# A change to a kernel

A Trainium2 kernel in raw Bass. Each change is traced through the code before it is run; then its result is given, and at the end why.

## The kernel

This version passes the check below. Parts that the changes do not touch are left out, as marked.

~~~python
import concourse.bass as bass
import numpy as np
from concourse import mybir
from contextlib import ExitStack
F32 = mybir.dt.float32
BF16 = mybir.dt.bfloat16
I32 = mybir.dt.int32
U32 = mybir.dt.uint32
ALU = mybir.AluOpType
ACT = mybir.ActivationFunctionType
AX = mybir.AxisListType
P = 128
B, S, D = 8, 256, 128
N = 64
HEADS = 16
HD = D // HEADS
TOPK = 32
E_N = 8
F = 512
FC = F // P
TILES = B * S // P
PAIRS = HEADS // 2
VW = 2 * HD + 2
# ... lines 24 to 27 left out
HALF = TOPK // 2
DROPPED = P * HEADS * (N - TOPK)
REMOVED = P * 2 * HEADS * 8
EPS = 1e-5
# ... lines 32 to 37 stand in the diff
WW = 2 * F + FC + D
C_ID, C_HM, C_IOTA = 0, 128, 144
C_EDGE = C_IOTA + E_N
# ... lines 41 to 51 stand in the diff
        def sb(name, shape, dt=F32):
            return ctx.enter_context(nc.sbuf_tensor(name, shape, dt))
        def ps(name, shape):
            return ctx.enter_context(nc.psum_tensor(name, shape, F32))
        def sem(name):
            return ctx.enter_context(nc.semaphore(name))
        x_all = sb("x_all", [P, TILES, D])
        const = sb("const", [P, C_W])
        ident = const[:, C_ID:C_ID + P]
        head_mask = const[:, C_HM:C_HM + HEADS]
        iota8 = const[:, C_IOTA:C_IOTA + E_N]
        edges = const[:, C_EDGE:C_EDGE + CT]
        upto_mask = const[:, C_UPTO:C_UPTO + E_N * E_N]
        unit_no = const[:, C_UNIT:C_UNIT + UNITS]
# ... lines 66 to 83 left out
        tg = sb("tg", [P, 2])
# ... lines 85 to 97 left out
        ranks = sb("ranks", [P, 2 * HEADS, HALF])
        cross = sb("cross", [P, HEADS, HALF])
        limit = sb("limit", [P, HEADS])
# ... lines 101 to 111 left out
        rden = sb("rden", [P, HEADS])
        cn = sb("cn", [P, D])
        c_t = sb("c_t", [P, P])
        x1_all = sb("x1_all", [P, TILES, D])
        stats2 = sb("stats2", [P, 6])
# ... lines 117 to 123 stand in the diff
        idxf = sb("idxf", [P, 1])
        dl = sb("dl", [P, 8])
        el = sb("el", [P, 8])
        esum = sb("esum", [P, 1])
        share = sb("share", [P, 1])
        share_all = sb("share_all", [P, TILES])
        chosen = sb("chosen", [P, TILES, E_N], BF16)
        before = sb("before", [P, P], BF16)
        ones_bf = sb("ones_bf", [P, P], BF16)
        full = sb("full", [P, E_N, CT])
# ... lines 134 to 147 stand in the diff
        xs_t = sb("xs_t", [P, 2, P])
        h_t = sb("h_t", [P, 2, FC, P])
        y_all = sb("y_all", [P, 2 * UNITS, D])
        y_back = x_all[:].rearrange("p (c t) d -> p c t d", c=CHUNKS)
        ps_s = ps("ps_s", [P, HEADS, N])
        ps_p = ps("ps_p", [P, PAIRS, P])
        ps_h = [ps("ps_h", [P, FC, P]), ps_s[:, 0:HEADS // 2, :].rearrange("p (c q) n -> p c (q n)", c=FC)]
# ... lines 155 to 162 stand in the diff
        ps_o = ps_att[:, 272:400]
        ps_l = ps_att[:, 400:408]
        ps_count = ps_att[0:1, 408:410]
        x_first, x_rest = sem("x_first"), sem("x_rest")
        w_q, w_kv, w_v, w_late, w_moe, consts_in = sem("w_q"), sem("w_kv"), sem("w_v"), sem("w_late"), sem("w_moe"), sem("consts_in")
# ... lines 168 to 171 left out
        xn_ready, xt_mm, xt_ready, q_mm, q_ready = sem("xn_ready"), sem("xt_mm"), sem("xt_ready"), sem("q_mm"), sem("q_ready")
        s_mm, s_ready = sem("s_mm"), sem("s_ready")
        paired, max_ready, negated = sem("paired"), sem("max_ready"), sem("negated")
        found, marked, penalised, removed = sem("found"), sem("marked"), sem("penalised"), sem("removed")
        crossed, limit_ready, drop_ready, z_ready = sem("crossed"), sem("limit_ready"), sem("drop_ready"), sem("z_ready")
        count_mm, count_read, drop_ok = sem("count_mm"), sem("count_read"), sem("drop_ok")
        drop_id_set, p_mm, pt_ready = sem("drop_id_set"), sem("p_mm"), sem("pt_ready")
# ... lines 179 to 190 stand in the diff
        xs_mm, xs_ready, h_mm, h_ready, y_mm, y_ready = (sem("xs_mm"), sem("xs_ready"), sem("h_mm"), sem("h_ready"),
                                                        sem("y_mm"), sem("y_ready"))
        out_ready, stored = sem("out_ready"), sem("stored")
        y_out = [sem(f"y_out{ch}") for ch in range(CHUNKS)]
        y_in = [[sem(f"y_in{ch}_{tt}") for tt in range(CT)] for ch in range(CHUNKS)]
        block = ctx.enter_context(nc.Block())
        class Unit:
            def __init__(self, chunk, turn, r, even=0):
                self.chunk, self.slot, self.uses = chunk, PLACES[chunk][r], turn + 1
# ... lines 200 to 206 stand in the diff
        def run(step_of, first, last):
# ... lines 208 to 214 stand in the diff
                    for k in range(k, min(a, last)):
                        peeled(k)
# ... lines 217 to 221 left out
                    k = b
                for k in range(k, last):
# ... lines 224 to 239 stand in the diff
                for r in range(TURN_FIRST, TURN_FIRST + RINGS[1]):
                    three([Unit(1, i + (r + d) // RINGS[1], (r + d) % RINGS[1], (r + d + UNITS) % 2) for d in range(3)])
            for i in range(len(last) - 2):
                three(last[i:i + 3])
            hidden(last[-1])
            out(last[-2])
# ... lines 246 to 251 stand in the diff
        def _(sp):
            sp.dma_start(x_all[:, 0:2, :], t["x"][:, 0:2, :]).then_inc(x_first, 16)
            sp.dma_start(const[:], t["const"]).then_inc(consts_in, 16)
            sp.dma_start(wq[:], t["wq"]).then_inc(w_q, 16)
            sp.dma_start(bq[:], t["bq"]).then_inc(w_q, 16)
            sp.wait_ge(k_ready, 1)
            sp.dma_start(x_all[:, 2:TILES, :], t["x"][:, 2:TILES, :]).then_inc(x_rest, 16)
            sp.wait_ge(zeros_set, 1)
# ... lines 260 to 291 stand in the diff
                with sp.Fori(0, turns) as i:
# ... lines 293 to 303 stand in the diff
                    sp.wait_ge(out_ready, ch * CT + tt + 2)
                    sp.dma_start(t["out"][:, ch * CT + tt:ch * CT + tt + 2, :], y_back[:, ch, tt:tt + 2, :]).then_inc(stored, 16)
            sp.wait_ge(stored, 16 * TILES // 2)
        @block.gpsimd
        def _(pool):
# ... lines 309 to 311 left out
            nc.gpsimd.memset(ones_col[:], 1.0).then_inc(consts_set, 1)
            nc.gpsimd.memset(ones_bf[:], 1.0).then_inc(consts_set, 1)
# ... lines 314 to 319 stand in the diff
            nc.gpsimd.memset(vb[64:128, :, :, 2 * HD + 1:VW], 1.0).then_inc(vb_zero, 1)
# ... lines 321 to 326 stand in the diff
                nc.gpsimd.tensor_scalar(r_[:, 2:3], mv_[:, 1:2], EPS, None, ALU.add).then_inc(var_sem, 1)
                pool.wait_ge(var_sem, n + 1)
# ... lines 329 to 331 left out
                nc.gpsimd.tensor_scalar(r_[:, 1:2], mv_[:, 0:1], r_[:, 0:1], -1.0, ALU.mult, ALU.mult).then_inc(r_sem, 1)
            def spread_keys(b):
# ... lines 334 to 353 stand in the diff
                pool.nop(nofuse=True)
                nc.gpsimd.tensor_tensor(rest[:, rows, :], top_mark[:, rows, :], lowest[:].unsqueeze(2).to_broadcast([P, HEADS, HN]),
                                        ALU.mult).then_inc(penalised, 1)
                pool.wait_ge(penalised, 2 * k + 1 + side)
                nc.gpsimd.tensor_tensor(rest[:, rows, :], rest[:, rows, :], pairs[:, par, rows, :], ALU.add).then_inc(removed, 1)
            def step(k, par, kk, half, units):
# ... lines 360 to 373 stand in the diff
                    for b in range(2 * kk + 3, min(2 * kk + 5, B)) if kk > -2 else (0,):
                        spread_keys(b)
                if has(kk, 0):
# ... lines 377 to 379 left out
                    nc.gpsimd.tensor_tensor(z_sb[:, par].rearrange("p j (h n) -> p (j h) n", h=2), s_sb[:, par],
                                            row_max[:, par].unsqueeze(2).to_broadcast([P, HEADS, N]),
# ... lines 382 to 391 stand in the diff
        def _(act):
            act.dma_start(wk[:], t["wk"]).then_inc(w_kv, 16)
# ... lines 394 to 407 left out
            def unit_rows(u):
                act.wait_ge(xs_mm, u.n + 1)
                act.wait_ge(h_mm, u.n + 1)
                nc.scalar.activation(xs_t[:, u.par, :], ps_xs, ACT.Copy).then_inc(xs_ready, 1)
            def unit_hidden(u):
                act.wait_ge(h_mm, u.n + 3)
                act.wait_ge(y_mm, u.n + 1)
                for c in range(FC):
                    last = nc.scalar.activation(h_t[:, u.par, c, :], ps_h[u.bank][:, c, :], ACT.Relu,
                                                bias=w_ring[:, u.slot, 2 * F + c:2 * F + c + 1])
                last.then_inc(h_ready, 1)
            def unit_out(u):
                act.wait_ge(y_mm, u.n + 3)
                nc.scalar.activation(y_all[:, bass.ds(u.n, 1), :].rearrange("p a d -> p (a d)"), ps_y[u.bank], ACT.Copy
                                     ).then_inc(y_ready, 1)
# ... lines 423 to 432 stand in the diff
                    nc.scalar.activation(xn2_t[:], ps_x2, ACT.Copy).then_inc(x2_ready, 1)
                if has(kk, -1):
# ... lines 435 to 439 left out
                if att:
                    act.wait_ge(p_mm, k)
                    if later(kk, 1, 1):
# ... lines 443 to 465 stand in the diff
                    nc.scalar.activation(k_t[:], ps_s[:, 0:8, :], ACT.Identity, bias=bk[:]).then_inc(k_ready, 1)
                if has(kk, -2):
                    act.wait_ge(xt_mm, k + 3)
                    nc.scalar.activation(xn_t[:, par, :], ps_xt, ACT.Copy).then_inc(xt_ready, 1)
                if has(kk, -2):
                    if kk == -2:
# ... lines 472 to 492 stand in the diff
                    for hh in range(2):
                        rows = slice(64 * hh, 64 * hh + 64)
                        src = ps_p[rows, :, :].rearrange("p b (j h d) -> p b j h d", h=2, d=HD)[:, :, :, hh, :]
                        nc.scalar.activation(vb[rows, :, :, hh * HD:hh * HD + HD], src, ACT.Copy).then_inc(v_ready, 1)
# ... lines 497 to 501 left out
        def _(dve):
            def find(k, par, r, side):
                src = rest[:] if r else pairs[:, par]
                for g in range(side * HEADS, side * HEADS + HEADS):
                    last = nc.vector.max(ranks[:, g, 8 * r:8 * r + 8], src[:, g, :])
# ... lines 507 to 528 left out
            def check_ties(k, par, kk):
# ... lines 530 to 534 left out
                dve.reg_load(ties, count_off[:].bitcast(I32))
                with dve.If_ne(ties, 0):
# ... lines 537 to 570 stand in the diff
                    dve.wait_ge(y_in[ch][tt], 16)
                    nc.vector.scalar_tensor_tensor(y_back[:, ch, tt, :], y_back[:, ch, tt, :], share_all[:, tile:tile + 1],
                                                   x1_all[:, tile, :], ALU.mult, ALU.add).then_inc(out_ready, 1)
            def step(k, par, kk, half, units):
                nxt = (par + 1) % 2
                sel, att, rou, fr, nx = has(kk, 0), has(kk, 1), has(kk, 2), has(kk, -2), has(kk, -1)
# ... lines 577 to 612 left out
                if rou:
                    dve.wait_ge(idxf_ready, k - 1)
                    nc.vector.tensor_scalar(chosen[:, bass.ds(k - 2, 1), :].rearrange("p a e -> p (a e)"), iota8, idxf[:],
                                            None, ALU.is_equal).then_inc(chosen_ready, 1)
                if sel:
# ... lines 618 to 625 stand in the diff
                if sel:
# ... lines 627 to 632 stand in the diff
                    if later(kk, -1, 1):
# ... lines 634 to 661 stand in the diff
                        dve.wait_ge(z_ready, k)
                    nc.vector.tensor_reduce(row_max[:, nxt], hi[:], AX.X, ALU.max).then_inc(max_ready, 1)
                if sel:
                    dve.wait_ge(limit_ready, k + 1)
# ... lines 666 to 682 left out
                if att:
                    dve.wait_ge(st2_raw, k)
                    if later(kk, 1, 1):
# ... lines 686 to 699 stand in the diff
        @block.tensor
        def _(pe):
            def unit_rows(u, fronts):
                pe.wait_ge(xs_in[u.slot], u.uses * 16)
                pe.wait_ge(xs_ready, u.n + 2)
                pe.wait_ge(q_ready, fronts)
                nc.tensor.transpose(ps_xs, xs_ring[:, u.slot, :], ident).then_inc(xs_mm, 1)
            def unit_hidden(u):
                pe.wait_ge(w_in[u.slot], u.uses * 16)
                pe.wait_ge(h_ready, u.n + 3 - u.back)
                pe.wait_ge(xs_ready, u.n + 3)
                for c in range(FC):
                    last = nc.tensor.matmul(ps_h[u.bank][:, c, :], w_ring[:, u.slot, c * P:c * P + P],
                                            xs_t[:, u.par, :], start=True, stop=True)
                last.then_inc(h_mm, 1)
            def unit_out(u):
                pe.wait_ge(y_ready, u.n + 3 - u.back)
                pe.wait_ge(h_ready, u.n + 3)
                y = ps_y[u.bank]
                for c in range(FC):
# ... lines 720 to 745 stand in the diff
                                          kb[:, bass.ds(next_batch, 1), heads, :].rearrange("p a h n -> p (a h n)"),
# ... lines 747 to 752 stand in the diff
                    if later(kk, -1, 1):
# ... lines 754 to 764 left out
                if att:
# ... lines 766 to 773 left out
                    for j in range(PAIRS):
                        nc.tensor.matmul(ps_p[:, j, :], z_sb[:, nxt, j, :], ident, start=True, stop=False, is_transpose=True)
                        last = nc.tensor.matmul(ps_p[:, j, :], drop[:, nxt, 2 * j:2 * j + 2, :].rearrange("p h n -> p (h n)"),
# ... lines 777 to 785 stand in the diff
                        pe.wait_ge(idx_ready, k - 1)
                    for j in range(PAIRS):
                        last = nc.tensor.matmul(ps_pv[:, j, :], p_t[:, j, :],
# ... lines 789 to 825 stand in the diff
                        pe.wait_ge(x1_ready, k)
# ... lines 827 to 834 stand in the diff
                    for b in range(B):
                        nc.tensor.matmul(ps_p[:, b, :], ctx_twice[:, b].rearrange("p a n -> p (a n)"), wv[:], start=True, stop=False)
                        last = nc.tensor.matmul(ps_p[:, b, :], ones_row[:], bv_row[:], start=False, stop=True)
                    last.then_inc(v_mm, 1)
            pe.sem_inc(h_mm, 2)
            pe.sem_inc(y_mm, 2)
            pe.wait_ge(w_kv, 48)
# ... lines 842 to 849 stand in the diff
    from concourse.bass_utils import run_bass_kernel_spmd
    a = {n: np.asarray(v) for n, v in inputs.items()}
    L = "L0_xattn_"
    M = "L0_ffn_"
    const = np.zeros((P, C_W), np.float32)
    const[:, C_ID:C_ID + P] = np.eye(P, dtype=np.float32)
    const[np.arange(P), C_HM + np.arange(P) // HD] = 1.0
    const[:, C_IOTA:C_IOTA + E_N] = np.arange(E_N, dtype=np.float32)
# ... lines 858 to 863 stand in the diff
        "x": a["x"].reshape(TILES, P, D).transpose(1, 0, 2),
        "const": const,
# ... lines 866 to 880 left out
    for n, v in arrays.items():
        v = np.ascontiguousarray(v)
        feed["in_" + n] = v
# ... lines 884 to 891 stand in the diff
~~~

## The check

Each version is built for the chip and then run in the instruction-level simulator with its race detector on. The run must end, and the outputs must be finite and agree with the reference within bounds. A version can fail by a data race, a semaphore race, a deadlock, NaN or inf, wrong values, a read of memory that it has not written, or a refusal by the build. The simulator fills memory that was never written with NaN and refuses most reads of bytes that still belong to an earlier tile.

## Change 1, to the kernel above

~~~diff
--- before.py
+++ after.py
@@ -32,6 +32,7 @@
 CHUNKS = 2
 CT = TILES // CHUNKS
 UNITS = CT + E_N - 1
+BLOCKS = E_N * CT + UNITS - CT
 RINGS = (4, 6)
 PLACES = (range(0, 4), range(4, 10))
 TURN_FIRST = 1
@@ -41,11 +42,10 @@
 C_UPTO = C_EDGE + CT
 C_UNIT = C_UPTO + E_N * E_N
 C_BEFORE = C_UNIT + UNITS
-C_W = C_BEFORE + P
+C_BASE = C_BEFORE + P
+C_W = C_BASE + E_N
 LOOPS = ((4, 8), (10, 14))
-PLANS, PLACED = 10, 6
 FIRST_UNITS = 10
-TILE_UNITS = 2 * (TILES - FIRST_UNITS)
 def build(nc, t):
     ctx = ExitStack()
     with ctx:
@@ -117,7 +117,6 @@
         mv2 = sb("mv2", [P, 2])
         rstd2 = sb("rstd2", [P, 3])
         xn2 = sb("xn2", [P, 2, D])
-        xn2_all = sb("xn2_all", [P, TILES, D])
         xn2_t = sb("xn2_t", [P, P])
         top8 = sb("top8", [P, 8])
         idx8 = sb("idx8", [P, 8], U32)
@@ -134,14 +133,21 @@
         n_units = sb("n_units", [P, E_N])
         upto = sb("upto", [P, E_N, E_N])
         last_unit = sb("last_unit", [P, E_N])
-        first_unit = sb("first_unit", [P, E_N])
-        place = sb("place", [P, CT, E_N])
-        place_own = sb("place_own", [P, CT, E_N])
-        slot_f = sb("slot_f", [P, CT])
-        slot = sb("slot", [P, CHUNKS, CT], U32)
+        seen = sb("seen", [P, CHUNKS, E_N], BF16)
+        base = sb("base", [1, E_N], BF16)
+        slot_terms = sb("slot_terms", [P, E_N])
+        slot_f = sb("slot_f", [P, 2])
+        slot_now = sb("slot_now", [P, 2], U32)
+        slot = sb("slot", [P, TILES])
+        back = sb("back", [P, TILES], U32)
+        moved = sb("moved", [P, E_N])
+        moved_terms = sb("moved_terms", [P, CT, E_N])
+        moved_own = sb("moved_own", [P, CT])
         past = sb("past", [1, UNITS, E_N])
-        expert_f = sb("expert_f", [1, UNITS])
-        expert = sb("expert", [1, CHUNKS, UNITS], I32)
+        past_less = sb("past_less", [1, UNITS, E_N])
+        less = sb("less", [P, E_N])
+        block_f = sb("block_f", [1, UNITS])
+        unit_block = sb("unit_block", [1, CHUNKS, UNITS], I32)
         zeros = sb("zeros", [P, D])
         w_ring = sb("w_ring", [P, sum(RINGS), WW])
         xs_ring = sb("xs_ring", [P, sum(RINGS), D])
@@ -155,8 +161,8 @@
         ps_y = [ps("ps_y", [P, 512])[:, 0:D], ps_p[:, 0, :]]
         ps_front = ps("ps_front", [P, 512])
         ps_xt, ps_q, ps_xs = ps_front[:, 0:128], ps_front[:, 128:256], ps_front[:, 256:384]
-        ps_rank = ps_front[:, 384:384 + CT * E_N].rearrange("p (t e) -> p t e", e=E_N)
-        ps_total = ps_front[:, 384 + CT * E_N:384 + (CT + 1) * E_N]
+        ps_rank = ps_front[:, 384:384 + E_N]
+        ps_total = ps_front[:, 384 + E_N:384 + 2 * E_N]
         ps_att = ps("ps_att", [P, 512])
         ps_pv = ps_att[:, 0:PAIRS * VW].rearrange("p (j v) -> p j v", v=VW)
         ps_c = ps_x2 = ps_att[:, 144:272]
@@ -179,12 +185,14 @@
         pv_mm, rden_ready, cn_ready, c_mm, ct_ready, o_mm = sem("pv_mm"), sem("rden_ready"), sem("cn_ready"), sem("c_mm"), sem("ct_ready"), sem("o_mm")
         x1_ready = sem("x1_ready")
         st2_raw, st2, var2, rsq2, r2 = sem("st2_raw"), sem("st2"), sem("var2"), sem("rsq2"), sem("r2")
-        xn2_kept = sem("xn2_kept")
         xn2_ready, x2_mm, x2_ready, l_mm = sem("xn2_ready"), sem("x2_mm"), sem("x2_ready"), sem("l_mm")
         top_ready, dl_ready, el_ready, idx_ready = sem("top_ready"), sem("dl_ready"), sem("el_ready"), sem("idx_ready")
         share_a, idxf_ready, share_ready, chosen_ready = sem("share_a"), sem("idxf_ready"), sem("share_ready"), sem("chosen_ready")
-        rank_mm, plan = sem("rank_mm"), sem("plan")
-        slot_ready, expert_ready, scattered, cleared = sem("slot_ready"), sem("expert_ready"), sem("scattered"), sem("cleared")
+        moves, moved_ready, back_ready = sem("moves"), sem("moved_ready"), sem("back_ready")
+        rank_mm, rank_read, total_read, plan = sem("rank_mm"), sem("rank_read"), sem("total_read"), sem("plan")
+        seen_zero, seen_ready = sem("seen_zero"), sem("seen_ready")
+        slot_ready, blocks_ready, cleared = sem("slot_ready"), sem("blocks_ready"), sem("cleared")
+        scattered = [sem(f"scattered{par}") for par in range(2)]
         zeros_set, before_set = sem("zeros_set"), sem("before_set")
         w_in = [sem(f"w_in{i}") for i in range(sum(RINGS))]
         xs_in = [sem(f"xs_in{i}") for i in range(sum(RINGS))]
@@ -200,7 +208,7 @@
                 self.j = turn * RINGS[chunk] + r
                 self.n = self.j + chunk * UNITS
                 self.par = even if type(turn) is not int else self.n % 2
-                beside_tiles = chunk == 0 and (type(turn) is not int or self.n < TILE_UNITS)
+                beside_tiles = chunk == 0 and (type(turn) is not int or self.n < UNITS)
                 self.bank, self.back = (0, 1) if beside_tiles else (self.par, 2)
         def unit(chunk, j):
             return Unit(chunk, j // RINGS[chunk], j % RINGS[chunk])
@@ -208,7 +216,7 @@
             def go(eng):
                 def peeled(k):
                     j = 2 * (k - FIRST_UNITS)
-                    js = range(j, j + 2) if FIRST_UNITS <= k < TILES else ()
+                    js = range(j, min(j + 2, UNITS)) if FIRST_UNITS <= k else ()
                     step_of(k, k % 2, k, k // 2, [unit(0, j) for j in js])
                 k = first
                 for a, b in LOOPS:
@@ -224,16 +232,16 @@
                     peeled(k)
             return go
         def units_after(eng, rows, hidden, out):
-            first = [unit(0, j) for j in range(TILE_UNITS, UNITS)] + [unit(1, j) for j in range(TURN_FIRST)]
+            first = [unit(1, j) for j in range(TURN_FIRST)]
             last = [unit(1, j) for j in range(TURN_FIRST + 2 * RINGS[1], UNITS)]
             def three(u):
                 rows(u[2])
                 hidden(u[1])
                 out(u[0])
-            rows(first[0])
-            rows(first[1])
-            hidden(first[0])
             ahead = [unit(1, TURN_FIRST + i) for i in range(2)]
+            rows((first + ahead)[0])
+            rows((first + ahead)[1])
+            hidden((first + ahead)[0])
             for i in range(len(first)):
                 three((first + ahead)[i:i + 3])
             with eng.Fori(0, 2) as i:
@@ -246,6 +254,8 @@
             out(last[-1])
         def has(k, lag):
             return k is None or 0 <= k - lag < TILES
+        def chunk_of_router(k, kk):
+            return int(k.max_val >= FIRST_UNITS) if kk is None else int(kk >= FIRST_UNITS)
         def later(k, lag, n):
             return k is None or k - lag >= n
         @block.sync
@@ -260,32 +270,35 @@
             sp.wait_ge(s_ready, 1)
             for ch in range(CHUNKS):
                 sp.dma_start(t["xs"][ch].rearrange("(j p) d -> p j d", p=P),
-                             zeros[:].unsqueeze(1).to_broadcast([P, UNITS, D])).then_inc(cleared, 16)
-            def unit_expert(u):
-                return sp.value_load(expert[0:1, u.chunk, bass.ds(u.j, 1)], min_val=0, max_val=E_N - 1)
-            def load_weights(u, e):
+                             zeros[:].unsqueeze(1).to_broadcast([P, BLOCKS, D])).then_inc(cleared, 16)
+            def unit_at(u):
+                return sp.value_load(unit_block[0:1, u.chunk, bass.ds(u.j, 1)], min_val=0, max_val=BLOCKS - 1)
+            def load_weights(u, block):
+                e = nc.s_assert_within(block // CT - block // (E_N * CT), min_val=0, max_val=E_N - 1)
                 sp.dma_start(w_ring[:, u.slot, :], t["w"][bass.ds(e, 1), :, :].rearrange("a p n -> (a p) n")
                              ).then_inc(w_in[u.slot], 16)
-            def load_rows(u):
-                sp.dma_start(xs_ring[:, u.slot, :], t["xs"][u.chunk][bass.ds(u.j * P, P), :]).then_inc(xs_in[u.slot], 16)
+            def load_rows(u, block):
+                sp.dma_start(xs_ring[:, u.slot, :], t["xs"][u.chunk][bass.ds(block * P, P), :]).then_inc(xs_in[u.slot], 16)
             def first_loads(ch):
-                sp.wait_ge(expert_ready, ch + 1)
-                for r in range(2):
-                    load_weights(unit(ch, r), unit_expert(unit(ch, r)))
-                sp.wait_ge(scattered, 16 * CT * (ch + 1))
-                for r in range(RINGS[ch]):
-                    load_rows(unit(ch, r))
-                    if r >= 2:
-                        load_weights(unit(ch, r), unit_expert(unit(ch, r)))
+                sp.wait_ge(blocks_ready, ch + 1)
+                block = unit_at(unit(ch, 0))
+                load_weights(unit(ch, 0), block)
+                for par in range(2):
+                    sp.wait_ge(scattered[par], 16 * CT // 2 * (ch + 1))
+                load_rows(unit(ch, 0), block)
+                for r in range(1, RINGS[ch]):
+                    block = unit_at(unit(ch, r))
+                    load_weights(unit(ch, r), block)
+                    load_rows(unit(ch, r), block)
             def store_then_load(u, ahead):
                 if ahead:
-                    e = unit_expert(ahead)
+                    block = unit_at(ahead)
                 sp.wait_ge(y_ready, u.n + 3)
+                if ahead:
+                    load_weights(ahead, block)
+                    load_rows(ahead, block)
                 sp.dma_start(t["ys"][u.chunk][bass.ds(u.j * P, P), :],
                              y_all[:, bass.ds(u.n, 1), :].rearrange("p a d -> p (a d)")).then_inc(y_out[u.chunk], 16)
-                if ahead:
-                    load_weights(ahead, e)
-                    load_rows(ahead)
             def stores_and_loads(ch):
                 ring = RINGS[ch]
                 turns = (UNITS - ring) // ring
@@ -293,11 +306,10 @@
                     for r in range(ring):
                         store_then_load(Unit(ch, i, r), Unit(ch, i + 1, r))
                 for j in range(turns * ring, UNITS):
-                    if ch == 0 and j == TILE_UNITS:
-                        first_loads(1)
                     store_then_load(unit(ch, j), unit(ch, j + ring) if j + ring < UNITS else None)
             first_loads(0)
             stores_and_loads(0)
+            first_loads(1)
             stores_and_loads(1)
             for ch in range(CHUNKS):
                 for tt in range(0, CT, 2):
@@ -314,6 +326,7 @@
             nc.gpsimd.memset(lowest[:], NEG).then_inc(consts_set, 1)
             nc.gpsimd.memset(removed_weight[:], DROPPED / REMOVED).then_inc(consts_set, 1)
             nc.gpsimd.memset(less_dropped[:], -float(DROPPED)).then_inc(consts_set, 1)
+            nc.gpsimd.memset(seen[:], 0.0).then_inc(seen_zero, 1)
             nc.gpsimd.memset(vb[:], 0.0).then_inc(vb_zero, 1)
             pool.wait_ge(vb_zero, 1)
             nc.gpsimd.memset(vb[0:64, :, :, 2 * HD:2 * HD + 1], 1.0).then_inc(vb_zero, 1)
@@ -321,6 +334,7 @@
             pool.wait_ge(consts_in, 16)
             pool.wait_ge(consts_set, 7)
             pool.wait_ge(vb_zero, 3)
+            pool.wait_ge(seen_zero, 1)
             def rsqrt(st_sem, var_sem, rsq_sem, r_sem, mv_, r_, n):
                 pool.wait_ge(st_sem, n + 1)
                 pool.nop(nofuse=True)
@@ -334,20 +348,28 @@
                 nc.gpsimd.tensor_tensor(kb[:, b, :, :], k_t[:, b, :].unsqueeze(1).to_broadcast([P, HEADS, N]),
                                         head_mask.unsqueeze(2).to_broadcast([P, HEADS, N]),
                                         ALU.mult).then_inc(kb_ready, 1)
-            def scatter(ch, tiles):
-                pool.wait_ge(cleared, 16 * CHUNKS)
-                pool.wait_ge(slot_ready, ch + 1)
-                pool.wait_ge(xn2_kept, CT * (ch + 1))
-                for tt in tiles:
-                    nc.gpsimd.indirect_dma_start(
-                        t["xs"][ch], bass.IndirectOffsetOnAxis(slot[:, ch, tt:tt + 1], 0),
-                        xn2_all[:, ch * CT + tt, :], None).then_inc(scattered, 16)
+            def scatter(k, par, kk, half):
+                ch = chunk_of_router(k, kk)
+                if kk == 2:
+                    pool.wait_ge(cleared, 16 * CHUNKS)
+                pool.wait_ge(rank_read, k - 1)
+                pool.nop(nofuse=True)
+                nc.gpsimd.tensor_copy(slot_now[:, par:par + 1], slot_f[:, par:par + 1]).then_inc(slot_ready, 1)
+                nc.gpsimd.tensor_copy(slot[:, bass.ds(k - 2, 1)], slot_f[:, par:par + 1]).then_inc(slot_ready, 1)
+                nc.gpsimd.tensor_tensor(seen[:, ch, :], seen[:, ch, :],
+                                        chosen[:, bass.ds(k - 2, 1), :].rearrange("p a e -> p (a e)"), ALU.add
+                                        ).then_inc(seen_ready, 1)
+                pool.wait_ge(slot_ready, 2 * k - 2)
+                pool.nop(nofuse=True)
+                nc.gpsimd.indirect_dma_start(t["xs"][ch], bass.IndirectOffsetOnAxis(slot_now[:, par:par + 1], 0),
+                                             xn2[:, par, :], None).then_inc(scattered[par], 16)
             def gather(ch):
+                pool.wait_ge(back_ready, ch + 1)
                 pool.wait_ge(y_out[ch], 16 * UNITS)
                 for tt in range(CT):
                     nc.gpsimd.indirect_dma_start(
                         y_back[:, ch, tt, :], None, t["ys"][ch],
-                        bass.IndirectOffsetOnAxis(slot[:, ch, tt:tt + 1], 0)).then_inc(y_in[ch][tt], 16)
+                        bass.IndirectOffsetOnAxis(back[:, ch * CT + tt:ch * CT + tt + 1], 0)).then_inc(y_in[ch][tt], 16)
             def take_out(k, par, side):
                 rows = slice(side * HEADS, side * HEADS + HEADS)
                 pool.wait_ge(marked, 2 * k + 1 + side)
@@ -360,14 +382,8 @@
                 if has(kk, 0):
                     take_out(k, par, 0)
                     take_out(k, par, 1)
-                if has(kk, 2):
-                    pool.wait_ge(xn2_ready, k - 1)
-                    nc.gpsimd.tensor_copy(xn2_all[:, bass.ds(k - 2, 1), :].rearrange("p a d -> p (a d)"), xn2[:, par, :]
-                                          ).then_inc(xn2_kept, 1)
                 if has(kk, -2):
                     rsqrt(st1, var1, rsq1, r1, mv[:, par, :], rstd[:, par, :], k + 2)
-                if kk == CT + 1:
-                    scatter(0, range(CT // 2))
                 if kk is not None:
                     if kk == -2:
                         pool.wait_ge(k_ready, 1)
@@ -382,10 +398,9 @@
                                             ALU.subtract).then_inc(z_ready, 1)
                 if has(kk, 1):
                     rsqrt(st2, var2, rsq2, r2, mv2[:], rstd2[:], k - 1)
-                if kk == CT + 1:
-                    scatter(0, range(CT // 2, CT))
+                if has(kk, 2):
+                    scatter(k, par, kk, half)
             run(step, -2, TILES + 2)(pool)
-            scatter(1, range(CT))
             gather(0)
             gather(1)
         @block.scalar
@@ -423,10 +438,12 @@
             def step(k, par, kk, half, units):
                 nxt = (par + 1) % 2
                 sel, att, rou = has(kk, 0), has(kk, 1), has(kk, 2)
-                u = units or [None, None]
-                if rou:
-                    if later(kk, 2, 1):
-                        act.wait_ge(xn2_kept, k - 2)
+                u = (units + [None, None])[:2]
+                if u[0]:
+                    unit_rows(u[0])
+                if rou:
+                    if later(kk, 2, 2):
+                        act.wait_ge(scattered[par], 16 * (half - 1))
                     norm(x1_all[:, bass.ds(k - 2, 1), :], rstd2, xn2[:, par, :], r2, k - 2, xn2_ready)
                 if rou:
                     act.wait_ge(x2_mm, k - 1)
@@ -443,23 +460,23 @@
                         act.wait_ge(pv_mm, k - 1)
                     nc.scalar.activation(p_t[:], ps_p[:], ACT.Exp, scale=SCALE).then_inc(pt_ready, 1)
                 if u[0]:
-                    unit_rows(u[0])
+                    unit_hidden(u[0])
                 if rou:
                     act.wait_ge(dl_ready, k - 1)
                     nc.scalar.activation(el[:], dl[:], ACT.Exp, accum_out=esum[:]).then_inc(el_ready, 1)
+                if u[1]:
+                    unit_rows(u[1])
                 if u[0]:
-                    unit_hidden(u[0])
+                    unit_out(u[0])
+                if u[1]:
+                    unit_hidden(u[1])
                 if att:
                     act.wait_ge(c_mm, k)
                     if later(kk, 1, 1):
                         act.wait_ge(o_mm, k - 1)
                     nc.scalar.activation(c_t[:], ps_c, ACT.Copy).then_inc(ct_ready, 1)
-                if u[1]:
-                    unit_rows(u[1])
                 if has(kk, -2):
                     norm(x_all[:, bass.ds(k + 2, 1), :], rstd[:, par, :], xn[:, par, :], r1, k + 2, xn_ready)
-                if u[1]:
-                    unit_hidden(u[1])
                 if kk == -2:
                     act.wait_ge(w_kv, 48)
                     act.wait_ge(k_mm, 1)
@@ -472,21 +489,19 @@
                         act.wait_ge(w_q, 32)
                     act.wait_ge(q_mm, k + 3)
                     nc.scalar.activation(q_t[:, par, :], ps_q, ACT.Identity, bias=bq[:]).then_inc(q_ready, 1)
-                if u[0]:
-                    unit_out(u[0])
                 if has(kk, -1):
                     act.wait_ge(paired, 2 * k + 3)
                     if later(kk, -1, 2):
                         act.wait_ge(removed, 2 * k)
                     nc.scalar.activation(pairs[:, nxt, HEADS:2 * HEADS, :], hi[:], ACT.Copy, scale=-1.0).then_inc(negated, 1)
+                if u[1]:
+                    unit_out(u[1])
                 if sel:
                     act.wait_ge(count_mm, k + 1)
                     if later(kk, 0, 1):
                         act.wait_ge(drop_ok, k)
                     nc.scalar.activation(count_sq[:], ps_count, ACT.Square, bias=less_dropped[:], accum_out=count_off[:]
                                          ).then_inc(count_read, 1)
-                if u[1]:
-                    unit_out(u[1])
                 if kk == -1:
                     act.wait_ge(v_mm, 1)
                     act.wait_ge(vb_zero, 3)
@@ -537,34 +552,43 @@
                     drop_exactly(nxt)
                 dve.sem_inc(drop_ok, 1)
             def dispatch(ch):
-                p0 = PLANS * ch + 1
-                dve.wait_ge(rank_mm, ch + 1)
+                p0 = 7 * ch + 1
+                dve.wait_ge(rank_mm, CT * (ch + 1))
                 nc.vector.tensor_tensor(full[:], ps_total.unsqueeze(2).to_broadcast([P, E_N, CT]),
-                                        edges.unsqueeze(1).to_broadcast([P, E_N, CT]), ALU.is_gt).then_inc(plan, 1)
+                                        edges.unsqueeze(1).to_broadcast([P, E_N, CT]), ALU.is_gt).then_inc(total_read, 1)
+                dve.wait_ge(total_read, ch + 1)
+                nc.vector.tensor_reduce(n_units[:], full[:], AX.X, ALU.add).then_inc(plan, 1)
                 dve.wait_ge(plan, p0)
-                nc.vector.tensor_reduce(n_units[:], full[:], AX.X, ALU.add).then_inc(plan, 1)
-                dve.wait_ge(plan, p0 + 1)
                 nc.vector.tensor_tensor(upto[:], n_units[:].unsqueeze(1).to_broadcast([P, E_N, E_N]),
                                         upto_mask.rearrange("p (a b) -> p a b", b=E_N), ALU.mult).then_inc(plan, 1)
-                dve.wait_ge(plan, p0 + 2)
+                nc.vector.tensor_scalar(less[:], n_units[:], -1.0, float(CT), ALU.mult, ALU.add).then_inc(plan, 1)
+                dve.wait_ge(plan, p0 + 1)
                 nc.vector.tensor_reduce(last_unit[:], upto[:], AX.X, ALU.add).then_inc(plan, 1)
                 dve.wait_ge(plan, p0 + 3)
-                nc.vector.tensor_tensor(first_unit[:], last_unit[:], n_units[:], ALU.subtract).then_inc(plan, 1)
-                dve.wait_ge(plan, p0 + 4)
-                nc.vector.scalar_tensor_tensor(place[:], first_unit[:].unsqueeze(1).to_broadcast([P, CT, E_N]), float(P),
-                                               ps_rank, ALU.mult, ALU.add).then_inc(plan, 1)
-                dve.wait_ge(plan, PLANS * ch + PLACED)
-                nc.vector.tensor_tensor(place_own[:], place[:], chosen[:, ch * CT:ch * CT + CT, :], ALU.mult).then_inc(plan, 1)
-                dve.wait_ge(plan, p0 + 6)
-                nc.vector.tensor_reduce(slot_f[:], place_own[:], AX.X, ALU.add).then_inc(plan, 1)
                 nc.vector.tensor_tensor(past[:], last_unit[0:1, :].unsqueeze(1).to_broadcast([1, UNITS, E_N]),
                                         unit_no[0:1, :].unsqueeze(2).to_broadcast([1, UNITS, E_N]), ALU.is_le).then_inc(plan, 1)
-                dve.wait_ge(plan, p0 + 7)
-                nc.vector.tensor_copy(slot[:, ch, :], slot_f[:]).then_inc(slot_ready, 1)
-                dve.wait_ge(plan, p0 + 8)
-                nc.vector.tensor_reduce(expert_f[:], past[:], AX.X, ALU.add).then_inc(plan, 1)
-                dve.wait_ge(plan, p0 + 9)
-                nc.vector.tensor_scalar(expert[:, ch, :], expert_f[:], float(E_N - 1), None, ALU.min).then_inc(expert_ready, 1)
+                dve.wait_ge(plan, p0 + 4)
+                nc.vector.tensor_tensor(past_less[:], past[:], less[0:1, :].unsqueeze(1).to_broadcast([1, UNITS, E_N]), ALU.mult
+                                        ).then_inc(plan, 1)
+                dve.wait_ge(plan, p0 + 5)
+                nc.vector.tensor_reduce(block_f[:], past_less[:], AX.X, ALU.add).then_inc(plan, 1)
+                dve.wait_ge(plan, p0 + 6)
+                nc.vector.tensor_tensor(unit_block[:, ch, :], block_f[:], unit_no[0:1, :], ALU.add).then_inc(blocks_ready, 1)
+            def units_places(ch):
+                p0 = 3 * ch + 1
+                own = slice(ch * CT, ch * CT + CT)
+                nc.vector.scalar_tensor_tensor(moved[:], iota8, -float(CT), last_unit[:], ALU.mult, ALU.add).then_inc(moves, 1)
+                dve.wait_ge(moves, p0)
+                nc.vector.tensor_tensor(moved[:], moved[:], n_units[:], ALU.subtract).then_inc(moves, 1)
+                dve.wait_ge(moves, p0 + 1)
+                nc.vector.tensor_tensor(moved_terms[:], moved[:].unsqueeze(1).to_broadcast([P, CT, E_N]), chosen[:, own, :],
+                                        ALU.mult).then_inc(moves, 1)
+                dve.wait_ge(moves, p0 + 2)
+                nc.vector.tensor_reduce(moved_own[:], moved_terms[:], AX.X, ALU.add).then_inc(moved_ready, 1)
+                dve.wait_ge(moved_ready, ch + 1)
+                dve.wait_ge(slot_ready, 2 * CT * (ch + 1))
+                nc.vector.scalar_tensor_tensor(back[:, own], moved_own[:], float(P), slot[:, own], ALU.mult, ALU.add
+                                               ).then_inc(back_ready, 1)
             def combine(ch):
                 for tt in range(CT):
                     tile = ch * CT + tt
@@ -618,8 +642,6 @@
                     dve.wait_ge(removed, 2 * k + 1)
                     dve.nop(nofuse=True)
                     find(k, par, 1, 0)
-                if kk == CT + 1:
-                    dispatch(0)
                 if rou:
                     dve.wait_ge(el_ready, k - 1)
                     nc.vector.reciprocal(share[:], esum[:]).then_inc(share_a, 1)
@@ -627,6 +649,24 @@
                     dve.wait_ge(removed, 2 * k + 2)
                     dve.nop(nofuse=True)
                     find(k, par, 1, 1)
+                if att:
+                    dve.wait_ge(pv_mm, k)
+                    den = ps_pv[:, :, 2 * HD:VW]
+                    nc.vector.reciprocal(rden[:].rearrange("p (j h) -> p j h", h=2), den).then_inc(rden_ready, 1)
+                if sel:
+                    dve.wait_ge(found, 4 * k + 4)
+                    nc.vector.scalar_tensor_tensor(cross[:], ranks[:, HEADS:2 * HEADS, :], -1.0, ranks[:, 0:HEADS, :],
+                                                   ALU.mult, ALU.min).then_inc(crossed, 1)
+                if rou:
+                    dve.wait_ge(share_a, k - 1)
+                    nc.vector.tensor_scalar(share_all[:, bass.ds(k - 2, 1)], share[:], tg[:, 1:2], None, ALU.mult
+                                            ).then_inc(share_ready, 1)
+                if att:
+                    dve.wait_ge(rden_ready, k)
+                    nc.vector.tensor_tensor(cn[:].rearrange("p (j h d) -> p j h d", h=2, d=HD),
+                                            ps_pv[:, :, 0:2 * HD].rearrange("p j (h d) -> p j h d", h=2),
+                                            rden[:].rearrange("p (j h) -> p j h", h=2).unsqueeze(3).to_broadcast([P, PAIRS, 2, HD]),
+                                            ALU.mult).then_inc(cn_ready, 1)
                 if nx:
                     low, high = s_sb[:, nxt, :, 0:HN], s_sb[:, nxt, :, HN:N]
                     dve.wait_ge(s_ready, k + 2)
@@ -634,28 +674,10 @@
                         dve.wait_ge(negated, k + 1)
                     nc.vector.tensor_tensor(hi[:], low, high, ALU.max).then_inc(paired, 1)
                 if sel:
-                    dve.wait_ge(found, 4 * k + 4)
-                    nc.vector.scalar_tensor_tensor(cross[:], ranks[:, HEADS:2 * HEADS, :], -1.0, ranks[:, 0:HEADS, :],
-                                                   ALU.mult, ALU.min).then_inc(crossed, 1)
+                    dve.wait_ge(crossed, k + 1)
+                    nc.vector.tensor_reduce(limit[:], cross[:], AX.X, ALU.max).then_inc(limit_ready, 1)
                 if nx:
                     nc.vector.tensor_tensor(pairs[:, nxt, 0:HEADS, :], low, high, ALU.min).then_inc(paired, 1)
-                if att:
-                    dve.wait_ge(pv_mm, k)
-                    den = ps_pv[:, :, 2 * HD:VW]
-                    nc.vector.reciprocal(rden[:].rearrange("p (j h) -> p j h", h=2), den).then_inc(rden_ready, 1)
-                if sel:
-                    dve.wait_ge(crossed, k + 1)
-                    nc.vector.tensor_reduce(limit[:], cross[:], AX.X, ALU.max).then_inc(limit_ready, 1)
-                if rou:
-                    dve.wait_ge(share_a, k - 1)
-                    nc.vector.tensor_scalar(share_all[:, bass.ds(k - 2, 1)], share[:], tg[:, 1:2], None, ALU.mult
-                                            ).then_inc(share_ready, 1)
-                if att:
-                    dve.wait_ge(rden_ready, k)
-                    nc.vector.tensor_tensor(cn[:].rearrange("p (j h d) -> p j h d", h=2, d=HD),
-                                            ps_pv[:, :, 0:2 * HD].rearrange("p j (h d) -> p j h d", h=2),
-                                            rden[:].rearrange("p (j h) -> p j h", h=2).unsqueeze(3).to_broadcast([P, PAIRS, 2, HD]),
-                                            ALU.mult).then_inc(cn_ready, 1)
                 if nx:
                     dve.wait_ge(paired, 2 * k + 3)
                     if later(kk, -1, 2):
@@ -686,14 +708,23 @@
                         dve.wait_ge(r2, k - 1)
                     dve.nop(nofuse=True)
                     nc.vector.bn_aggr(mv2[:], stats2[:]).then_inc(st2, 1)
+                if rou:
+                    dve.wait_ge(rank_mm, k - 1)
+                    if later(kk, 2, 2):
+                        dve.wait_ge(slot_ready, 2 * k - 6)
+                    nc.vector.scalar_tensor_tensor(slot_terms[:], ps_rank, 1.0,
+                                                   chosen[:, bass.ds(k - 2, 1), :].rearrange("p a e -> p (a e)"),
+                                                   ALU.mult, ALU.mult, accum_out=slot_f[:, par:par + 1]).then_inc(rank_read, 1)
+                if kk in (CT + 1, TILES + 1):
+                    dispatch(kk // CT - 1)
+                    units_places(kk // CT - 1)
                 if kk == -1:
                     dve.wait_ge(consts_in, 16)
                     nc.vector.tensor_scalar(drop_id[:], ident, DROP, None, ALU.mult).then_inc(drop_id_set, 1)
                     nc.vector.tensor_copy(before[:], const[:, C_BEFORE:C_BEFORE + P]).then_inc(before_set, 1)
+                    nc.vector.tensor_copy(base[:], const[0:1, C_BASE:C_BASE + E_N]).then_inc(before_set, 1)
             ties = ctx.enter_context(dve.register("ties"))
             run(step, -2, TILES + 2)(dve)
-            dve.wait_ge(chosen_ready, TILES)
-            dispatch(1)
             dve.wait_ge(share_ready, TILES)
             combine(0)
             combine(1)
@@ -720,26 +751,35 @@
                     nc.tensor.matmul(y, h_t[:, u.par, c, :], w_ring[:, u.slot, F + c * D:F + c * D + D],
                                      start=(c == 0), stop=False)
                 nc.tensor.matmul(y, ones_row[:], w_ring[0:1, u.slot, 2 * F + FC:WW], start=False, stop=True).then_inc(y_mm, 1)
-            def rank(ch):
-                pe.wait_ge(chosen_ready, CT * (ch + 1))
-                pe.wait_ge(before_set, 1)
-                pe.wait_ge(q_ready, min(CT * (ch + 1) + 3, TILES))
-                pe.wait_ge(xs_ready, 2 + ch * TILE_UNITS)
-                own = chosen[:, ch * CT:ch * CT + CT, :]
+            def rank(k, kk, units):
+                ch = chunk_of_router(k, kk)
+                own = chosen[:, bass.ds(k - 2, 1), :].rearrange("p a e -> p (a e)")
+                pe.wait_ge(chosen_ready, k - 1)
+                if kk == 2:
+                    pe.wait_ge(before_set, 2)
+                    pe.wait_ge(seen_zero, 1)
+                if later(kk, 2, 1):
+                    pe.wait_ge(seen_ready, k - 2)
+                pe.wait_ge(q_ready, (k + 3) if kk is None else min(kk + 3, TILES))
+                if units:
+                    pe.wait_ge(xs_ready, units[-1].n + 3)
+                if kk in (CT + 1, TILES + 1):
+                    nc.tensor.matmul(ps_total, ones_bf[:], seen[:, ch, :], start=True, stop=False)
+                    nc.tensor.matmul(ps_total, ones_bf[:], own, start=False, stop=True)
                 nc.tensor.matmul(ps_rank, before[:], own, start=True, stop=False)
-                for tt in range(CT - 1):
-                    left = CT - 1 - tt
-                    nc.tensor.matmul(ps_rank[:, tt + 1:CT, :], ones_bf[:],
-                                     own[:, tt:tt + 1, :].to_broadcast([P, left, E_N]), start=False, stop=(left == 1))
-                for tt in range(CT):
-                    last = nc.tensor.matmul(ps_total, ones_bf[:], own[:, tt, :], start=(tt == 0), stop=(tt == CT - 1))
-                last.then_inc(rank_mm, 1)
+                nc.tensor.matmul(ps_rank, ones_bf[:], seen[:, ch, :], start=False, stop=False)
+                nc.tensor.matmul(ps_rank, ones_bf[0:1, :], base[:], start=False, stop=True).then_inc(rank_mm, 1)
+            def ranks_left(k, kk):
+                if later(kk, 3, 0):
+                    pe.wait_ge(rank_read, k - 2)
+                if kk == CT + 2:
+                    pe.wait_ge(total_read, 1)
             def step(k, par, kk, half, units):
                 nxt = (par + 1) % 2
                 att, rou = has(kk, 1), has(kk, 2)
                 att_batch, next_batch = (half - 1 + par, half + par) if kk is None else ((kk - 1) // 2, (kk + 1) // 2)
                 fronts = k + 2 if kk is None else min(kk + 2, TILES)
-                u = units or [None, None]
+                u = (units + [None, None])[:2]
                 def scores(hh):
                     heads = slice(8 * hh, 8 * hh + 8)
                     mm = nc.tensor.matmul(ps_s[:, heads, :], q_t[:, nxt, :],
@@ -747,6 +787,9 @@
                                           start=True, stop=True)
                     if hh == 1:
                         mm.then_inc(s_mm, 1)
+                if u[0]:
+                    ranks_left(k, kk)
+                    unit_rows(u[0], fronts)
                 if has(kk, -1):
                     pe.wait_ge(q_ready, k + 2)
                     pe.wait_ge(kb_ready, B if kk is None else next_batch + 1)
@@ -777,9 +820,7 @@
                                                 drop_id[:], start=False, stop=True)
                     last.then_inc(p_mm, 1)
                 if u[0]:
-                    unit_rows(u[0], fronts)
-                if kk == CT + 1:
-                    rank(0)
+                    unit_hidden(u[0])
                 if att:
                     pe.wait_ge(pt_ready, k)
                     if later(kk, 1, 1):
@@ -789,37 +830,39 @@
                                                 vb[:, bass.ds(att_batch, 1), j, :].rearrange("p a v -> p (a v)"),
                                                 start=True, stop=True)
                     last.then_inc(pv_mm, 1)
+                if u[1]:
+                    unit_rows(u[1], fronts)
                 if u[0]:
-                    unit_hidden(u[0])
+                    unit_out(u[0])
+                if u[1]:
+                    unit_hidden(u[1])
                 if att:
                     pe.wait_ge(cn_ready, k)
                     nc.tensor.transpose(ps_c, cn[:], ident).then_inc(c_mm, 1)
-                if u[1]:
-                    unit_rows(u[1], fronts)
                 if att:
                     pe.wait_ge(ct_ready, k)
                     if kk == 1:
                         pe.wait_ge(w_late, 64)
                     nc.tensor.matmul(ps_o, c_t[:], wo[:], start=True, stop=False)
                     nc.tensor.matmul(ps_o, ones_row[:], bo_row[:], start=False, stop=True).then_inc(o_mm, 1)
-                if u[1]:
-                    unit_hidden(u[1])
                 if has(kk, -2):
                     pe.wait_ge(xn_ready, k + 3)
                     if later(kk, -2, 1):
                         pe.wait_ge(q_ready, k + 2)
                     if units:
                         pe.wait_ge(xs_ready, units[-1].n + 3)
-                    if kk == CT + 1:
-                        pe.wait_ge(plan, PLACED)
+                    if not units:
+                        ranks_left(k, kk)
                     nc.tensor.transpose(ps_xt, xn[:, par, :], ident).then_inc(xt_mm, 1)
                 if has(kk, -2):
                     pe.wait_ge(xt_ready, k + 3)
                     if kk == -2:
                         pe.wait_ge(w_q, 32)
                     nc.tensor.matmul(ps_q, wq[:], xn_t[:, par, :], start=True, stop=True).then_inc(q_mm, 1)
-                if u[0]:
-                    unit_out(u[0])
+                if rou:
+                    rank(k, kk, units)
+                if u[1]:
+                    unit_out(u[1])
                 if has(kk, 0):
                     pe.wait_ge(drop_ready, k + 1)
                     if att:
@@ -827,8 +870,6 @@
                     nc.tensor.matmul(ps_count[:, 0:1], count[:, 2:3], ones_col[:], start=True, stop=True)
                     nc.tensor.matmul(ps_count[:, 1:2], count[:, 0:1], removed_weight[:], start=True, stop=False)
                     nc.tensor.matmul(ps_count[:, 1:2], count[:, 1:2], removed_weight[:], start=False, stop=True).then_inc(count_mm, 1)
-                if u[1]:
-                    unit_out(u[1])
                 if kk == -1:
                     pe.wait_ge(w_v, 48)
                     pe.wait_ge(consts_set, 7)
@@ -842,8 +883,8 @@
             nc.tensor.matmul(ps_s[:, 0:8, :], wk[:], ctx_t[:], start=True, stop=True).then_inc(k_mm, 1)
             pe.wait_ge(consts_in, 16)
             run(step, -2, TILES + 2)(pe)
-            rank(1)
-            pe.wait_ge(plan, PLANS + PLACED)
+            pe.wait_ge(rank_read, TILES)
+            pe.wait_ge(total_read, CHUNKS)
             units_after(pe, lambda u: unit_rows(u, TILES), unit_hidden, unit_out)
 def kernel(**inputs):
     import concourse.bacc as bacc
@@ -858,6 +899,7 @@
     const[:, C_EDGE:C_EDGE + CT] = P * np.arange(CT)
     const[:, C_UPTO:C_UPTO + E_N * E_N] = np.tril(np.ones((E_N, E_N))).ravel()
     const[:, C_UNIT:C_UNIT + UNITS] = np.arange(UNITS)
+    const[:, C_BASE:C_BASE + E_N] = P * CT * np.arange(E_N)
     const[:, C_BEFORE:C_BEFORE + P] = np.triu(np.ones((P, P)), 1)
     c = a["ctx_1024"].transpose(2, 0, 1)
     arrays = {
@@ -884,8 +926,8 @@
         t[n] = nc.dram_tensor("in_" + n, v.shape, F32, kind="ExternalInput").ap()
     out = nc.dram_tensor("out", (TILES, P, D), F32, kind="ExternalOutput").ap()
     t["out"] = out.rearrange("t p d -> p t d")
-    for n in ("xs", "ys"):
-        t[n] = [nc.dram_tensor(f"{n}{ch}", (UNITS * P, D), F32, kind="Internal").ap() for ch in range(CHUNKS)]
+    for n, blocks in (("xs", BLOCKS), ("ys", UNITS)):
+        t[n] = [nc.dram_tensor(f"{n}{ch}", (blocks * P, D), F32, kind="Internal").ap() for ch in range(CHUNKS)]
     build(nc, t)
     r = run_bass_kernel_spmd(nc, [feed], core_ids=[0])
     return r.results[0]["out"].reshape(B, S, D)
~~~

### Trace

1. Hunks in order.
- Constants: BLOCKS = 8*8+15-8 = 71, C_BASE added, PLANS, PLACED and TILE_UNITS gone.
- Buffers: xn2_all and place* leave; seen, base, slot_f[2], slot_now[2], slot, back, moved*, past_less, less, block_f, unit_block come.
- PSUM: ps_rank is ps_front 384:392, ps_total is 392:400.
- Semaphores: xn2_kept and expert_ready go; moves, rank_read, total_read, seen_*, blocks_ready, back_ready, scattered[2] come.
- Unit and run: all 15 chunk 0 units sit beside tiles (k = 10..17); units_after starts at chunk 1.
- SP: block number loaded, loads placed before the store, first_loads(1) after all of chunk 0.
- Pool: a scatter per tile from xn2; gather by back.
- ACT and PE: unit pieces moved; rank per tile. DVE: dispatch and units_places in steps 9 and 17, some blocks moved.
- Host: base columns; xs has 71 blocks.

2. Is the new placement right? base is 1024*e, so a row goes to 1024*e plus its rank among earlier rows of the chunk. Rank = `before` within the tile + `ones_bf` x seen. The largest base is 7168 = 7*1024, exact in BF16; seen stays at or below 8, exact. The PSUM sum is fp32. Largest index is 8191, below 71*128 = 9088.

3. Does a unit find its block? For j in expert e, past marks all e' < e, so block = j + sum(8 - n[e']) = 8e + j - first. Past the end, block = j + 64 - sum(n), at least 64 and at most 14+64-8 = 70. `block // CT - block // (E_N * CT)` gives 8-1 = 7 there. All inside the asserts, and those blocks hold cleared zeros. back = slot + 128*(last - n - 8e) = 128*first + rank, inside 15 blocks.

4. Plan counts, ch 0: n_units makes 1, upto 2, less 3, last_unit 4, past 5, past_less 6, block_f 7. The waits p0, p0+1, p0+3, p0+4, p0+5, p0+6 are 1, 2, 4, 5, 6, 7. Each covers its operand, `less` included by 4. For ch 1 everything shifts by 7. moves gives 1, 2, 3 against waits 1, 2, 3; the in-place `moved` is behind the first. `wait_ge(slot_ready, 2*CT*(ch+1))` is 16, which Pool reaches in step 9 (2*8).

5. PSUM bank of ps_front: can DVE read ps_rank while PE writes or ACT reads the bank? The PSUM page of the Trainium skill makes any two engines on one bank and quadrant a collision. Before rank, PE waits `q_ready` k+3 and, with units, `xs_ready` units[-1].n+3, so all ACT reads are over. The next PE write is either unit_rows(u0) or the xn transpose, and each has ranks_left: rank_read k-2, which is the step before. Step 10 adds total_read 1. ACT reads only after such a write. Steps 14 to 17 have units, so ranks_left runs there too; after the run `rank_read, TILES` and `total_read, CHUNKS` close the end.

6. Accumulation: ps_total opens and closes before ps_rank starts, so the second start cannot drop a partial sum. ps_rank's three matmuls have nothing between them.

7. Reuse of slot_f[:, par]: DVE at k waits slot_ready 2k-6; after Pool step k-2 the count is 2(k-3) = 2k-6. For k = 4 that is 2. Pool waits 2k-2 before the DMA: its own two copies are complete, as the cross-core note on GPSIMD would demand.

8. Reuse of slot_now[:, par] and xn2[:, par] under the scatter. ACT waits `scattered[par]` 16*(half-1): k = 4 and 5 give 16, k = 10 gives 64, k = 17 gives 112 (seven odd steps 3..15). Is slot_now covered without a wait of its own? Pool's rank_read k-1 follows rank_mm, chosen, the logits and ACT's xn2 of this step, which stood behind that wait. Covered. One DMA per semaphore is in flight, so SP's 64 and 128 cannot be met by mixed increments.

9. seen: Pool adds after rank_read k-1, which follows PE's reads of it; PE of the next step waits seen_ready k-2, the number of finished adds. The earlier add is ordered through that same chain. Chunk 1 starts at k = 10 (tile 8) and seen[:, 1] was zeroed under seen_zero. Loops 4..7 and 10..13 lie each on one side of FIRST_UNITS.

10. DRAM: cleared 32 is waited at kk == 2, and SP issues the clears after s_ready 1, met in step -1, so no cycle. Loads stand behind all chunk scatters, hence behind the clears. Scatters of one chunk name different rows.

11. Deadlock through step order, k = 10. PE: rows u0, scores, P transposes, hidden u0, pv, rows u1, out u0, hidden u1, c, o, xt, q, rank, out u1. ACT: rows u0, xn2, exp P, hidden u0, el, rows u1, out u0, hidden u1, c_t, xn, xt, q, out u1. Each ACT item follows its PE producer, and dl_ready comes from early DVE work. PE rank needs the q and xs copies, the early chosen and, by `seen_ready` k-2, Pool's add of the step before. DVE waits rank_mm after the stats, and no ACT item before q waits on that. The first rows of step 10 wait for SP, which needs DVE's and Pool's step 9 ends; neither needs PE step 10. Closed.

12. Last trips of units: k = 17 has j = 14 only; the padded list gives None second. n = 14 has bank 0. Unit 15 takes bank 1, unit 16 bank 0 waits h_ready 17, which is unit 14. units_after: rows 15, 16, hidden 15, three(15,16,17), then the loop makes outs of j = 1..12 and rows to j = 14, then hidden 14, out 13, out 14. ACT rows of unit 17 wait h_mm 18, unit 15's hidden, already issued by PE.

13. SP: a slot is reloaded after y_ready n+3, so its matmuls are complete. Chunk 1 uses places 4 to 9. gather waits back_ready and all 15 y_out stores; x_all tiles under y_back were last read before that chain.

14. DVE moves: cross waits found 4k+4, cn waits rden_ready, hi waits s_ready and negated, pairs come after removed 2k+2. ACT's s copy precedes its unit waits on later work as far as printed. The lines where the loops build `units` are left out; a None there would break `units + [None, None]`, but peeled passes lists. The default reduction of `accum_out` is likewise not printed.

15. Weighing: no printed fault is found. The riskiest new access is DVE's read of ps_rank in the bank shared with ps_xt, ps_q and ps_xs, closed by ranks_left before each next write and by the q_ready and xs_ready waits in rank. The unseen loop lines and the operand forms leave a small risk of a refusal. The forecast is a pass.

Verdict before the run: it passes the check (chance of passing: 83 in 100).

### Result

The version passed the check.

## Why change 1 passed

A near version failed with a data race:

~~~text
RaceCondition: Single-core race (core 0)
WRITE(ys0) without proper synchronization with prior op WRITE(ys0) that updates y_out0 to 224, but this WRITE only waited on y_out0 >= 160. Both are SDMA packets (numbered per (queue, engine) ring, over the whole run, in the order their producers registered them): prior is packets on HWDGE queue of SP (qSPDynamicHW) engines 0,1,2,3,4,5,6,7,8,9,10,11,12,13,14,15 (#50 on engine 0); current is packets on HWDGE queue of SP (qSPDynamicHW) engines 0,1,2,3,4,5,6,7,8,9,10,11,12,13,14,15 (#51 on engine 0): same ring (engine 0), but no packet from #50 up to (not including) #51 carries DMB or WB, and a b [cut]
[cut]
~~~

From that version to this one (the hunks that bear on the fault; 3 others are left out):

~~~diff
--- before.py
+++ after.py
@@ -33,4 +33,5 @@
 CT = TILES // CHUNKS
 UNITS = CT + E_N - 1
+BLOCKS = E_N * CT + UNITS - CT
 RINGS = (4, 6)
 PLACES = (range(0, 4), range(4, 10))
@@ -138,10 +139,13 @@
         slot_f = sb("slot_f", [P, 2])
         slot_now = sb("slot_now", [P, 2], U32)
-        slot = sb("slot", [P, TILES], U32)
+        slot = sb("slot", [P, TILES])
+        back = sb("back", [P, TILES], U32)
+        moved = sb("moved", [P, E_N])
+        moved_terms = sb("moved_terms", [P, CT, E_N])
+        moved_own = sb("moved_own", [P, CT])
         past = sb("past", [1, UNITS, E_N])
         past_less = sb("past_less", [1, UNITS, E_N])
-        less = sb("less", [1, E_N])
+        less = sb("less", [P, E_N])
         block_f = sb("block_f", [1, UNITS])
-        block_g = sb("block_g", [1, UNITS])
         unit_block = sb("unit_block", [1, CHUNKS, UNITS], I32)
         zeros = sb("zeros", [P, D])
@@ -266,9 +271,10 @@
             for ch in range(CHUNKS):
                 sp.dma_start(t["xs"][ch].rearrange("(j p) d -> p j d", p=P),
-                             zeros[:].unsqueeze(1).to_broadcast([P, E_N * CT, D])).then_inc(cleared, 16)
+                             zeros[:].unsqueeze(1).to_broadcast([P, BLOCKS, D])).then_inc(cleared, 16)
             def unit_at(u):
-                return sp.value_load(unit_block[0:1, u.chunk, bass.ds(u.j, 1)], min_val=0, max_val=E_N * CT - 1)
+                return sp.value_load(unit_block[0:1, u.chunk, bass.ds(u.j, 1)], min_val=0, max_val=BLOCKS - 1)
             def load_weights(u, block):
-                sp.dma_start(w_ring[:, u.slot, :], t["w"][bass.ds(block // CT, 1), :, :].rearrange("a p n -> (a p) n")
+                e = nc.s_assert_within(block // CT - block // (E_N * CT), min_val=0, max_val=E_N - 1)
+                sp.dma_start(w_ring[:, u.slot, :], t["w"][bass.ds(e, 1), :, :].rearrange("a p n -> (a p) n")
                              ).then_inc(w_in[u.slot], 16)
             def load_rows(u, block):
@@ -286,5 +292,4 @@
                     load_rows(unit(ch, r), block)
             def store_then_load(u, ahead):
-                own = unit_at(u)
                 if ahead:
                     block = unit_at(ahead)
@@ -293,5 +298,5 @@
                     load_weights(ahead, block)
                     load_rows(ahead, block)
-                sp.dma_start(t["ys"][u.chunk][bass.ds(own * P, P), :],
+                sp.dma_start(t["ys"][u.chunk][bass.ds(u.j * P, P), :],
                              y_all[:, bass.ds(u.n, 1), :].rearrange("p a d -> p (a d)")).then_inc(y_out[u.chunk], 16)
             def stores_and_loads(ch):
@@ -355,12 +361,14 @@
                                         ).then_inc(seen_ready, 1)
                 pool.wait_ge(slot_ready, 2 * k - 2)
+                pool.nop(nofuse=True)
                 nc.gpsimd.indirect_dma_start(t["xs"][ch], bass.IndirectOffsetOnAxis(slot_now[:, par:par + 1], 0),
                                              xn2[:, par, :], None).then_inc(scattered[par], 16)
             def gather(ch):
+                pool.wait_ge(back_ready, ch + 1)
                 pool.wait_ge(y_out[ch], 16 * UNITS)
                 for tt in range(CT):
                     nc.gpsimd.indirect_dma_start(
                         y_back[:, ch, tt, :], None, t["ys"][ch],
-                        bass.IndirectOffsetOnAxis(slot[:, ch * CT + tt:ch * CT + tt + 1], 0)).then_inc(y_in[ch][tt], 16)
+                        bass.IndirectOffsetOnAxis(back[:, ch * CT + tt:ch * CT + tt + 1], 0)).then_inc(y_in[ch][tt], 16)
             def take_out(k, par, side):
                 rows = slice(side * HEADS, side * HEADS + HEADS)
@@ -545,30 +553,41 @@
                 dve.sem_inc(drop_ok, 1)
             def dispatch(ch):
-                p0 = 9 * ch + 1
+                p0 = 7 * ch + 1
                 dve.wait_ge(rank_mm, CT * (ch + 1))
-                nc.vector.tensor_tensor(full[:], ps_total[0:1, :].unsqueeze(2).to_broadcast([1, E_N, CT]),
-                                        edges[0:1, :].unsqueeze(1).to_broadcast([1, E_N, CT]), ALU.is_gt).then_inc(total_read, 1)
+                nc.vector.tensor_tensor(full[:], ps_total.unsqueeze(2).to_broadcast([P, E_N, CT]),
+                                        edges.unsqueeze(1).to_broadcast([P, E_N, CT]), ALU.is_gt).then_inc(total_read, 1)
                 dve.wait_ge(total_read, ch + 1)
                 nc.vector.tensor_reduce(n_units[:], full[:], AX.X, ALU.add).then_inc(plan, 1)
                 dve.wait_ge(plan, p0)
-                nc.vector.tensor_tensor(upto[:], n_units[:].unsqueeze(1).to_broadcast([1, E_N, E_N]),
-                                        upto_mask[0:1, :].rearrange("p (a b) -> p a b", b=E_N), ALU.mult).then_inc(plan, 1)
+                nc.vector.tensor_tensor(upto[:], n_units[:].unsqueeze(1).to_broadcast([P, E_N, E_N]),
+                                        upto_mask.rearrange("p (a b) -> p a b", b=E_N), ALU.mult).then_inc(plan, 1)
                 nc.vector.tensor_scalar(less[:], n_units[:], -1.0, float(CT), ALU.mult, ALU.add).then_inc(plan, 1)
                 dve.wait_ge(plan, p0 + 1)
                 nc.vector.tensor_reduce(last_unit[:], upto[:], AX.X, ALU.add).then_inc(plan, 1)
                 dve.wait_ge(plan, p0 + 3)
-                nc.vector.tensor_tensor(past[:], last_unit[:].unsqueeze(1).to_broadcast([1, UNITS, E_N]),
+                nc.vector.tensor_tensor(past[:], last_unit[0:1, :].unsqueeze(1).to_broadcast([1, UNITS, E_N]),
                                         unit_no[0:1, :].unsqueeze(2).to_broadcast([1, UNITS, E_N]), ALU.is_le).then_inc(plan, 1)
                 dve.wait_ge(plan, p0 + 4)
-                nc.vector.tensor_tensor(past_less[:], past[:], less[:].unsqueeze(1).to_broadcast([1, UNITS, E_N]), ALU.mult
+                nc.vector.tensor_tensor(past_less[:], past[:], less[0:1, :].unsqueeze(1).to_broadcast([1, UNITS, E_N]), ALU.mult
                                         ).then_inc(plan, 1)
                 dve.wait_ge(plan, p0 + 5)
                 nc.vector.tensor_reduce(block_f[:], past_less[:], AX.X, ALU.add).then_inc(plan, 1)
                 dve.wait_ge(plan, p0 + 6)
-                nc.vector.tensor_tensor(block_g[:], block_f[:], unit_no[0:1, :], ALU.add).then_inc(plan, 1)
-                dve.wait_ge(plan, p0 + 7)
-                nc.vector.tensor_scalar(unit_block[:, ch, :], block_g[:], float(E_N * CT - 1), None, ALU.min).then_inc(plan, 1)
-                dve.wait_ge(plan, p0 + 8)
-                dve.sem_inc(blocks_ready, 1)
+                nc.vector.tensor_tensor(unit_block[:, ch, :], block_f[:], unit_no[0:1, :], ALU.add).then_inc(blocks_ready, 1)
+            def units_places(ch):
+                p0 = 3 * ch + 1
+                own = slice(ch * CT, ch * CT + CT)
+                nc.vector.scalar_tensor_tensor(moved[:], iota8, -float(CT), last_unit[:], ALU.mult, ALU.add).then_inc(moves, 1)
+                dve.wait_ge(moves, p0)
+                nc.vector.tensor_tensor(moved[:], moved[:], n_units[:], ALU.subtract).then_inc(moves, 1)
+                dve.wait_ge(moves, p0 + 1)
+                nc.vector.tensor_tensor(moved_terms[:], moved[:].unsqueeze(1).to_broadcast([P, CT, E_N]), chosen[:, own, :],
+                                        ALU.mult).then_inc(moves, 1)
+                dve.wait_ge(moves, p0 + 2)
+                nc.vector.tensor_reduce(moved_own[:], moved_terms[:], AX.X, ALU.add).then_inc(moved_ready, 1)
+                dve.wait_ge(moved_ready, ch + 1)
+                dve.wait_ge(slot_ready, 2 * CT * (ch + 1))
+                nc.vector.scalar_tensor_tensor(back[:, own], moved_own[:], float(P), slot[:, own], ALU.mult, ALU.add
+                                               ).then_inc(back_ready, 1)
             def combine(ch):
                 for tt in range(CT):
@@ -699,4 +718,5 @@
                 if kk in (CT + 1, TILES + 1):
                     dispatch(kk // CT - 1)
+                    units_places(kk // CT - 1)
                 if kk == -1:
                     dve.wait_ge(consts_in, 16)
@@ -907,6 +927,6 @@
     out = nc.dram_tensor("out", (TILES, P, D), F32, kind="ExternalOutput").ap()
     t["out"] = out.rearrange("t p d -> p t d")
-    for n in ("xs", "ys"):
-        t[n] = [nc.dram_tensor(f"{n}{ch}", (E_N * CT * P, D), F32, kind="Internal").ap() for ch in range(CHUNKS)]
+    for n, blocks in (("xs", BLOCKS), ("ys", UNITS)):
+        t[n] = [nc.dram_tensor(f"{n}{ch}", (blocks * P, D), F32, kind="Internal").ap() for ch in range(CHUNKS)]
     build(nc, t)
     r = run_bass_kernel_spmd(nc, [feed], core_ids=[0])
~~~

The place most easily broken is the `ys` store. Units past the last used block are surplus, and several SP stores are in flight together on `y_out`. This version stores each unit at `t["ys"][u.chunk][bass.ds(u.j * P, P), :]`, so the 15 destinations of a chunk are disjoint and need no order among themselves. The gather then reads through `back` = 128*first + rank, which matches unit numbering.

The near version stored at `own * P` with `own = unit_at(u)`, and `unit_block` was capped by `float(E_N * CT - 1), None, ALU.min`. For a surplus unit the uncapped number j + 64 - sum(n) is at least 64, so every surplus unit got block 63 and wrote the same rows of `ys0`. The message shows it: the prior store brings `y_out0` to 224 = 14*16, and the current one, likely the fifteenth, waited only for 160. That these are units 13 and 14, both at block 63, is likely; the message names no rows.

The rule is the DMA page's: two DMAs on one queue or engine are not ordered in their writes, only a completion semaphore orders them. On the read side `BLOCKS` = 71 gives surplus units blocks 64 to 70, cleared zeros, and `block // CT - block // (E_N * CT)` brings the expert back to 7.

The trace in hindsight. The forecast was right. Step 5 is wrong in one point: step 10 does not add the wait on `total_read`. Steps 10 to 13 run in the second loop of `LOOPS`, where `kk` is None, as `chunk_of_router` shows with its `kk is None` branch, so `if kk == CT + 2` is never true. The read of `ps_total` in step 9 is ordered before PE's first row transpose by another chain: `total_read`, the plan, `blocks_ready`, SP's row load and PE's wait on `xs_in`. Step 3 decided most: blocks 64 to 70 for surplus units, expert 7, and `back` inside 15 blocks. It did not say that the stores of one chunk must name different rows; step 10 said so only of the scatters, and step 13 counted the 15 `y_out` stores without testing their destinations. That is the risk the near run exposes, so the trace closed it only by implication. Step 15 named another risk, the `ps_rank` bank. For `ps_rank` the closure by the `rank_read` wait in `ranks_left` holds; for `ps_total` in step 10 it is the `blocks_ready` and `xs_in` chain that closes it. Steps 11 and 14 leaned on left-out lines (`dl_ready`'s producer, the loops' `units`); the result settles those doubts for the simulator, including the form of the operands. Behaviour on a chip: not run.

To carry over. When padded or surplus work units take a computed block number, check whether a cap can give two of them the same DMA destination; stores in flight on one queue need disjoint rows or a completion wait between them.
